# A change to a kernel

A Trainium2 kernel in raw Bass. Each change is traced through the code before it is run; then its result is given, and at the end why.

## The inputs

From the reference program:

~~~python
kernel_name = 'mk_xattn_seq_d4_seqx_r8_9da980'
~~~

The reference program's inputs, by name, type and shape:

~~~text
x: float32 [16, 128, 256]
ctx_1024: float32 [16, 128, 128]
pos_1xS: int32 [1, 128]
mask_BxS_ik0: int32 [16, 128]
mask_BxS2_bk0: bool [16, 128]
L0_xattn_ln_in_w: float32 [256]
L0_xattn_ln_post_attn_w: float32 [256]
L0_xattn_ln_post_cross_w: float32 [256]
L0_xattn_v_qkv: float32 [256, 768]
L0_xattn_l_qkv: float32 [256, 768]
L0_xattn_v_dense: float32 [256, 256]
L0_xattn_l_dense: float32 [256, 256]
L0_xattn_cq_w: float32 [256, 128]
L0_xattn_ckv_w: float32 [128, 256]
L0_xattn_cdense_w: float32 [128, 256]
L0_xattn_v_gate: float32 [256, 688]
L0_xattn_v_up: float32 [256, 688]
L0_xattn_v_down: float32 [688, 256]
L0_xattn_l_gate: float32 [256, 688]
L0_xattn_l_up: float32 [256, 688]
L0_xattn_l_down: float32 [688, 256]
L1_xattn_ln_q_g: float32 [256]
L1_xattn_ln_q_b: float32 [256]
L1_xattn_Wq: float32 [256, 1024]
L1_xattn_Wkv: float32 [128, 2048]
L1_xattn_Wo: float32 [1024, 256]
L1_xattn_attn_gate: float32 [1]
L1_xattn_ln_ff_g: float32 [256]
L1_xattn_ln_ff_b: float32 [256]
L1_xattn_W1: float32 [256, 1024]
L1_xattn_W2: float32 [1024, 256]
L1_xattn_ff_gate: float32 [1]
L2_xattn_W_mem: float32 [256, 128]
L2_xattn_W_gate: float32 [256, 512]
L2_xattn_b_gate: float32 [256]
L2_xattn_norm_w: float32 [256]
L3_xattn_W_mem: float32 [256, 128]
L3_xattn_W_gate: float32 [256, 512]
L3_xattn_b_gate: float32 [256]
L3_xattn_norm_w: float32 [256]
~~~

## The kernel

This version passes the check below. Parts that the changes do not touch are left out, as marked.

~~~python
from contextlib import ExitStack
import numpy as np
import concourse.bass as bass
from concourse import mybir
P = 128
BATCHES, SEQ, DIM, CTX = 16, 128, 256, 128
TOKENS = BATCHES * SEQ
GROUP = 4
GROUPS = BATCHES // GROUP
GT = GROUP * SEQ
FC = DIM // P
HEADS = 16
QUAD = 4
QUADS = GROUP * HEADS // QUAD
HD0, HD0C, HD1 = 16, 8, 64
# ... lines 16 to 19 left out
REST_AT = 64
# ... lines 21 to 24 left out
EPS_RMS, EPS_LN = 1e-6, 1e-5
MASKED = -3.38e38
F32, F32R, BF16, I32, U8 = (mybir.dt.float32, mybir.dt.float32r, mybir.dt.bfloat16, mybir.dt.int32,
# ... lines 28 to 33 left out
class Signal:
    def __init__(self, sem):
        self.sem, self.start, self.total, self.per_group = sem, 0, 0, 0
    def block(self, per_group, groups=GROUPS, amount=1):
        self.start += self.total
        self.per_group, self.amount = per_group * amount, amount
        self.total = self.per_group * groups
    def upto(self, g, n):
        return g * self.per_group + (self.start + n * self.amount)
# ... lines 43 to 51 left out
def build(nc, a, out):
    with ExitStack() as ctx:
        persistent(nc, ctx, a, out)
def persistent(nc, ctx, a, out):
    count = [0]
    def sb(name, shape, dt=F32, on=ctx):
        count[0] += 1
        return on.enter_context(nc.sbuf_tensor(f"{name}_{count[0]}", shape, dt))
    def signal(name):
        return Signal(ctx.enter_context(nc.semaphore(name)))
    x_t = sb("x_t", [P, FC, TOKENS])
    expert = sb("expert", [P, 2, TOKENS], BF16)
    rest_mask = sb("rest_mask", [P, TOKENS], BF16)
    keys = sb("keys", [1, TOKENS // 4], I32)
    ident = sb("ident", [P, P])
    ident_b = sb("ident_b", [P, P], BF16)
    causal = sb("causal", [P, P], BF16)
    ones_row = sb("ones_row", [1, P], BF16)
    mean_w = sb("mean_w", [P, P])
    rope = sb("rope", [P, 2, 2, SEQ])
    scales = sb("scales", [P, 9, FC])
    eps_cols = sb("eps_cols", [P, 2])
    gates = sb("gates", [P, 2])
    weights_a = sb("weights_a", [P, 8448])
    weights_b = sb("weights_b", [P, 6144])
    pair = [ctx.enter_context(nc.psum_tensor(f"pair{i}", [P, 2, GT], F32)) for i in range(4)]
# ... lines 78 to 84 stand in the diff
        scores_ready max_ready p_ready turned_ready pt_ready ctx_ready recip_ready norm_ready
        back_ready back_out mix_ready out_ready x_done act_ready hid_ready hid_free
        memt_ready mem_out bias_half xnh_ready xnl_ready high_ready low_ready wh_ready wl_ready""".split()
    s = {n: signal(n) for n in names}
# ... lines 89 to 103 left out
    at = 0
    w_qk, at = wa(at, 2, FC, 2 * DIM)
    w_v, at = wa(at, 2, FC, DIM)
    w_dense, at = wa(at, 2, FC, DIM)
    at = 0
    w_cq, at = wb(at, FC, P)
    w_ck, at = wb(at, P)
    w_cv, at = wb(at, P)
    w_cdense, at = wb(at, DIM)
    at = 0
    w_gate, at = wa(at, FC, HTILES * P)
    w_up, at = wa(at, FC, HTILES * P)
    w_down, at = wa(at, HTILES, DIM)
    at = 0
    w_q1, at = wb(at, FC, HEADS * HD1)
    w_k1, at = wb(at, HEADS * HD1)
    w_v1, at = wb(at, HEADS * HD1)
    w_o1, at = wb(at, 8, DIM)
    assert at <= 6144
    at = 0
    w_ff1, at = wa(at, FC, MLP1)
    w_ff2, at = wa(at, 8, DIM)
    fuse_w = []
    for take in (wb, wa):
        w_mem, at = take(0, DIM)
        w_g, at = take(at, 4, DIM)
        b_g, at = take(at, FC)
# ... lines 131 to 146 left out
        w.block(len(some), groups=1, amount=16)
    def load_weights(eng, n):
        for dst, src in loads[n]:
            eng.dma_start(dst, src).then_inc(w_ready[n].sem, 16)
    def weights_there(eng, n):
# ... lines 152 to 223 stand in the diff
            self.eps_col = eps_cols[:, 0:1] if bias is None else eps_cols[:, 1:2]
            self.mean_bank, self.square_bank = bank[banks[0]], bank[banks[1]]
            self.xn = sb("xn", [P, FC, GT], F32, own)
            self.dev = sb("dev", [P, GT], F32, own)
            self.tight = tight
            self.sq = self.xn if tight else sb("sq", [P, FC, GT], F32, own)
# ... lines 230 to 233 left out
        def x(self, g):
            return tok(x_t[:], g) if self.src is None else self.src[:]
        def square(self, eng, g):
            if self.bias is None:
                eng.activation(self.sq[:], self.x(g), ACT.Square).then_inc(s["sq_ready"].sem, 1)
            else:
                eng.wait_ge(s["centre_ready"].sem, s["centre_ready"].upto(g, FC))
                eng.activation(self.sq[:], self.xn[:], ACT.Square).then_inc(s["sq_ready"].sem, 1)
        def root(self, eng, g):
            n = s["mean_ready"].per_group
            eng.wait_ge(s["mean_ready"].sem, s["mean_ready"].upto(g, n))
            used = s["xn_ready" if self.tight else "rstd_ready"]
            if self.ahead:
                eng.wait_ge(used.sem, used.upto(g, 0))
            eng.activation(self.dev[:], self.square_bank, ACT.Sqrt, bias=self.eps_col).then_inc(s["dev_ready"].sem, 1)
        def mean(self, eng, g):
            for c in range(FC):
                mm = eng.matmul(self.mean_bank, mean_w[:], x_t[:, c, bass.ds(g * GT, GT)], start=c == 0, stop=c == FC - 1)
            mm.then_inc(s["mean_ready"].sem, 1)
        def tensor(self, eng, g):
            eng.wait_ge(s["sq_ready"].sem, s["sq_ready"].upto(g, 1))
            for c in range(FC):
                mm = eng.matmul(self.square_bank, mean_w[:], self.sq[:, c, :], start=c == 0, stop=c == FC - 1)
            mm.then_inc(s["mean_ready"].sem, 1)
# ... lines 258 to 266 left out
        def scaled(self, eng, g):
            eng.wait_ge(s["rstd_ready"].sem, s["rstd_ready"].upto(g, 1))
            for c in range(FC):
                src = self.xn[:, c, :] if self.bias is not None else self.x(g)[:, c]
                eng.scalar_tensor_tensor(out=self.xn[:, c, :], in0=src, scalar=scales[:, self.scale, c:c + 1],
                                         in1=self.rstd[:], op0=ALU.mult, op1=ALU.mult).then_inc(s["xn_ready"].sem, 1)
        def biased(self, eng, g):
            for c in range(FC):
                eng.wait_ge(s["xn_ready"].sem, s["xn_ready"].upto(g, c + 1))
                eng.tensor_scalar(self.xn[:, c, :], self.xn[:, c, :], scales[:, self.bias, c:c + 1], None,
                                  ALU.add).then_inc(s["xn_ready"].sem, 1)
        def pool(self, eng, g):
            eng.wait_ge(s["rstd_ready"].sem, s["rstd_ready"].upto(g, 1))
            for c in range(FC):
                eng.tensor_tensor(self.xn[:, c, :], self.xn[:, c, :], self.rstd[:], ALU.mult).then_inc(s["xn_ready"].sem, 1)
            for c in range(FC):
                eng.wait_ge(s["xn_ready"].sem, s["xn_ready"].upto(g, c + 1))
                eng.tensor_scalar(self.xn[:, c, :], self.xn[:, c, :], scales[:, self.scale, c:c + 1],
                                  scales[:, self.bias, c:c + 1], ALU.mult, ALU.add).then_inc(s["xn_ready"].sem, 1)
        def vector(self, eng, g):
            self.reciprocal(eng, g)
            self.scaled(eng, g)
            if self.bias is not None:
                self.biased(eng, g)
# ... lines 291 to 296 left out
    def split_product(eng, to, factors, start=True, stop=True):
# ... lines 298 to 304 left out
        def __init__(self, own, hd, score, bias, value, turns, unit, post, head=None):
# ... lines 306 to 425 left out
    class Split:
# ... lines 427 to 432 left out
        def high(self, eng, g, i):
# ... lines 434 to 436 left out
            eng.activation(self.parts[i][:, 0], self.src[:], ACT.Copy).then_inc(s["hi_ready"].sem, 1)
        def rest(self, eng, g, i):
            eng.wait_ge(s["hi_ready"].sem, s["hi_ready"].upto(g, i + 1))
            eng.tensor_tensor(self.res[:], self.src[:], self.parts[i][:, 0], ALU.subtract).then_inc(s["res_ready"].sem, 1)
# ... lines 441 to 450 left out
    def stack_rows(eng, stack, parts, which, part, base, rows):
        for slot, has in enumerate(SLOT_PARTS):
            if has[which] == part:
                at = base + slot * rows
                eng.dma_start(stack[at:at + rows, :, :], parts[:, part]).then_inc(s["stacked"].sem, 16)
    def residual(eng, g, banks, ready, n):
        eng.wait_ge(ready.sem, ready.upto(g, n))
        for m in range(FC):
            xs = x_t[:, m, bass.ds(g * GT, GT)]
            eng.tensor_tensor(xs, xs, banks[m], ALU.add).then_inc(s["x_done"].sem, 1)
# ... lines 461 to 463 left out
    def around(front, back=None):
        def between(eng, n, slot):
            g, at = divmod(n, QUADS)
            if back and g >= 1:
                back(eng, g - 1, at, slot)
# ... lines 469 to 481 stand in the diff
            rot = sb("rot", [P, 2, GT], F32, own)
            split = Split(own, rot, 2)
            spare_a = weights_a[0:SLOTS * HD0, 4096:4096 + HEADS * GT // 2].bitcast(BF16).rearrange("p (h n) -> p h n", h=HEADS)
            spare_b = weights_b[0:SLOTS * HD0, 1024:1024 + HEADS * GT // 2].bitcast(BF16).rearrange("p (h n) -> p h n", h=HEADS)
            q_stack = [sb("q_stack", [SLOTS * HD0, HEADS, GT], BF16, own)[:], spare_a]
            k_stack = [sb("k_stack", [SLOTS * HD0, HEADS, GT], BF16, own)[:], spare_b]
            val = sb("val", [P, 2, GROUP, HEADS, HD0 + 1], F32, own)
            mixed = sb("mixed", [P, 2, FC, GT], F32, own)
            for n, k in (("xv_ready", 1), ("xl_ready", 1), ("proj_ready", 4), ("rot_part", 8), ("rot_ready", 4),
                         ("v_ready", GROUP), ("v_out_a", GROUP // 2), ("v_out_d", GROUP // 2), ("back_out", 2 * GROUP),
# ... lines 492 to 494 left out
            s["setup_p"].block(1, 1)
            def causal_bias(eng, g, to, b):
                eng.matmul(to, ident_b[:], causal[:].unsqueeze(1).to_broadcast([P, QUAD, SEQ]), start=True, stop=False,
                           skip_group_check=True)
            def post(eng, u):
                g, b = divmod(u, GROUP)
                if b == 0 and g:
                    eng.wait_ge(s["out_ready"].sem, s["out_ready"].upto(g - 1, FC))
                src = bank[5][:, 0:FC * P].rearrange("p (c n) -> p c n", c=FC)
                for e in range(2):
                    mask = expert[:, e, u * SEQ:(u + 1) * SEQ].unsqueeze(1).to_broadcast([P, FC, SEQ])
                    eng.tensor_tensor(mixed[:, e, :, b * SEQ:(b + 1) * SEQ], src, mask, ALU.mult)\
                       .then_inc(s["back_out"].sem, 1)
            def score(g, b, h):
                cols = slice(b * SEQ, (b + 1) * SEQ)
                return q_stack[g % 2][:, h, cols], k_stack[g % 2][:, h, cols]
            att = Attention(own, HD0, score, causal_bias, lambda g, b, h: val[:, g % 2, b, h, :], FC, HEADS // QUAD, post)
            att.takes = 2
            def project(eng, g, i, half):
                if i == 0 and half == 0:
                    eng.wait_ge(s["xv_ready"].sem, s["xv_ready"].upto(g, 1))
# ... lines 516 to 522 left out
                product(eng, bank[6 + half], [(w_qk[:, e, c, col:col + P], xe[:, e, c, :])
                                              for e in range(2) for c in range(FC)]).then_inc(s["proj_ready"].sem, 1)
# ... lines 525 to 534 left out
            def mean(eng, g):
                if g:
                    eng.wait_ge(s["v_out_a"].sem, s["v_out_a"].upto(g - 1, GROUP // 2))
                norm.tensor(eng, g)
            def output(eng, g, m):
                if m == 0:
                    eng.wait_ge(s["back_out"].sem, s["back_out"].upto(g, 2 * GROUP))
                    eng.wait_ge(s["v_out_d"].sem, s["v_out_d"].upto(min(g + 1, GROUPS - 1), GROUP // 2))
                    eng.wait_ge(s["v_out_a"].sem, s["v_out_a"].upto(min(g + 1, GROUPS - 1), GROUP // 2))
# ... lines 544 to 547 left out
            def pe_front(eng, g, at, slot):
# ... lines 549 to 555 left out
                elif (at, slot) == (15, 2):
                    eng.wait_ge(s["stacked"].sem, s["stacked"].upto(g, 4 * SLOTS))
                    for out_of in (s["v_out_a"], s["v_out_d"]):
                        eng.wait_ge(out_of.sem, out_of.upto(g, GROUP // 2))
# ... lines 560 to 562 left out
            def rotated(eng, g, i, half):
                eng.wait_ge(s["proj_ready"].sem, s["proj_ready"].upto(g, 2 * i + half + 1))
                if half == 0 and (g or i):
                    eng.wait_ge(s["rot_ready"].sem, s["rot_ready"].upto(g, 2 * i))
                for k, to in enumerate((rot_c, rot_s)):
                    eng.tensor_tensor(to[:, half].rearrange("p (b n) -> p b n", n=SEQ),
                                      bank[6 + half].rearrange("p (b n) -> p b n", n=SEQ),
                                      rope[:, i, k, :].unsqueeze(1).to_broadcast([P, GROUP, SEQ]),
                                      ALU.mult).then_inc(s["rot_part"].sem, 1)
            def take_values(eng, g, b):
                eng.wait_ge(s["v_ready"].sem, s["v_ready"].upto(g, b + 1))
                to, src = val[:, g % 2, b, :, 0:HD0], bank[6 + b % 2][:, 0:DIM].rearrange("p (h d) -> p h d", h=HEADS)
                if b % 2:
                    eng.activation(to, src, ACT.Copy).then_inc(s["v_out_a"].sem, 1)
                else:
                    eng.tensor_copy(to, src).then_inc(s["v_out_d"].sem, 1)
            def add(eng, g, m):
                eng.wait_ge(s["out_ready"].sem, s["out_ready"].upto(g, m + 1))
                xs = x_t[:, m, g * GT:(g + 1) * GT]
                eng.tensor_tensor(xs, xs, bank[6 + m], ALU.add).then_inc(s["x_done"].sem, 1)
            def dve_front(eng, g, at, slot):
                if (at, slot) == (2, 2):
                    norm.reciprocal(eng, g)
                elif (at, slot) == (3, 2):
                    if g:
                        eng.wait_ge(s["xv_ready"].sem, s["xv_ready"].upto(g - 1, 1))
# ... lines 589 to 593 left out
                    take_values(eng, g, at - 12)
            def dve_back(eng, g, at, slot):
                if at in (6, 7) and slot == 2:
                    add(eng, g, at - 6)
# ... lines 598 to 603 stand in the diff
                    elif at in (10, 12):
                        split.high(eng, g, (at - 10) // 2)
                    elif at in (11, 13):
                        split.middle(eng, g, (at - 10) // 2)
# ... lines 608 to 610 left out
            with nc.Block() as block:
                @block.sync
                def _(eng):
                    for g in range(GROUPS):
                        for i, stack in enumerate((q_stack, k_stack)):
                            if g >= 2 and i == 0:
                                att.wait(eng, "scores_ready", QUADS * (g - 1))
                            for part in range(3):
                                split.part_there(eng, g, i, part)
                                for half in range(2):
                                    stack_rows(eng, stack[g % 2], split.parts[i][:, :, half, :], i, part,
# ... lines 622 to 635 stand in the diff
                                eng.wait_ge(s["hi_ready"].sem, s["hi_ready"].upto(g, i))
                                eng.wait_ge(s["res_ready"].sem, s["res_ready"].upto(g, i))
                            eng.tensor_tensor(rot[:, 0], rot_c[:, 0], rot_s[:, 1], ALU.subtract).then_inc(s["rot_ready"].sem, 1)
                            eng.tensor_tensor(rot[:, 1], rot_c[:, 1], rot_s[:, 0], ALU.add).then_inc(s["rot_ready"].sem, 1)
                            eng.wait_ge(s["rot_ready"].sem, s["rot_ready"].upto(g, 2 * i + 2))
                            split.rest(eng, g, i)
                            split.low(eng, g, i)
# ... lines 643 to 661 stand in the diff
    def cross_attention():
        with ExitStack() as own:
            norm = Norm(own, W_LN_CROSS, ahead=True)
            context = sb("context", [P, GT], F32, own)
# ... lines 666 to 668 left out
            val = sb("val", [P, 2, GROUP, HEADS, HD0C + 1], F32, own)
            gathered = sb("gathered", [P, GT], F32, own)
            for n, k in (("proj_ready", 2), ("rot_ready", 2), ("v_ready", 1), ("v_out_d", 1),
                         ("back_out", GROUP), ("out_ready", FC), ("x_done", FC)):
# ... lines 673 to 679 stand in the diff
                if b == 0 and g:
                    eng.wait_ge(s["out_ready"].sem, s["out_ready"].upto(g - 1, FC))
                eng.tensor_copy(gathered[:, b * SEQ:(b + 1) * SEQ], bank[5][:, 0:SEQ]).then_inc(s["back_out"].sem, 1)
            def score(g, b, h):
                cols = slice(b * SEQ, (b + 1) * SEQ)
                return stack[:, g % 2, 0, h, cols], stack[:, g % 2, 1, h, cols]
            att = Attention(own, HD0C, score, no_bias, lambda g, b, h: val[:, g % 2, b, h, :], 1, HEADS // QUAD, post)
# ... lines 687 to 691 left out
            def project(eng, g):
                norm.there(eng, g)
                product(eng, bank[6], [(w_cq[:, c, :], norm.xn[:, c, :]) for c in range(FC)])\
                    .then_inc(s["proj_ready"].sem, 1)
                eng.wait_ge(s["ctx_loaded"].sem, s["ctx_loaded"].upto(g, 1))
                eng.wait_ge(s["dev_ready"].sem, s["dev_ready"].upto(g, 1))
                product(eng, bank[7], [(w_ck, context[:])]).then_inc(s["proj_ready"].sem, 1)
            def output(eng, g):
                eng.wait_ge(s["back_out"].sem, s["back_out"].upto(g, GROUP))
# ... lines 701 to 712 left out
            def pe_front(eng, g, at, slot):
# ... lines 714 to 729 left out
            def add(eng, g, m):
                eng.wait_ge(s["out_ready"].sem, s["out_ready"].upto(g, m + 1))
                xs = x_t[:, m, g * GT:(g + 1) * GT]
                eng.tensor_tensor(xs, xs, bank[6 + m], ALU.add).then_inc(s["x_done"].sem, 1)
            def dve_front(eng, g, at, slot):
                if (at, slot) == (2, 2):
                    norm.reciprocal(eng, g)
                elif (at, slot) == (3, 2):
                    if g:
                        eng.wait_ge(s["proj_ready"].sem, s["proj_ready"].upto(g - 1, 1))
# ... lines 740 to 745 left out
            def take_projected(eng, g):
                if g:
                    eng.wait_ge(s["res_ready"].sem, s["res_ready"].upto(g - 1, 1))
                eng.wait_ge(s["proj_ready"].sem, s["proj_ready"].upto(g, 1))
                eng.activation(qk[:, 0], bank[6], ACT.Copy, scale=HD0C ** -0.5).then_inc(s["rot_ready"].sem, 1)
                eng.wait_ge(s["proj_ready"].sem, s["proj_ready"].upto(g, 2))
                eng.activation(qk[:, 1], bank[7], ACT.Copy).then_inc(s["rot_ready"].sem, 1)
            def act_front(eng, g, at, slot):
                if slot == 0:
                    if at == 0:
                        norm.square(eng, g)
                    elif at == 1:
                        norm.root(eng, g)
# ... lines 759 to 764 left out
            with nc.Block() as block:
                @block.sync
                def _(eng):
                    for g in range(GROUPS):
                        if g:
                            eng.wait_ge(s["v_ready"].sem, s["v_ready"].upto(g - 1, 1))
                        eng.dma_start(context[:], a["ctx"][:, g * GT:(g + 1) * GT]).then_inc(s["ctx_loaded"].sem, 16)
                        if g == 0:
                            load_weights(eng, 2)
                        if g >= 2:
                            att.wait(eng, "scores_ready", QUADS * (g - 1))
                        for part in range(3):
                            split.part_there(eng, g, 0, part)
                            for i in range(2):
                                stack_rows(eng, stack[:, g % 2, i], split.parts[0][:, :, i, :], i, part, 0, HD0C)
# ... lines 780 to 785 stand in the diff
                @block.scalar
                def _(eng):
                    eng.wait_ge(s["setup_p"].sem, s["setup_p"].upto(0, 1))
                    first_front(eng, act_front)
                    att.scalar(eng, around(act_front))
                @block.vector
                def _(eng):
                    eng.wait_ge(s["setup_p"].sem, s["setup_p"].upto(0, 1))
                    first_front(eng, dve_front)
                    att.vector(eng, around(dve_front, dve_back))
                    for m in range(FC):
                        add(eng, GROUPS - 1, m)
                @block.tensor
                def _(eng):
                    weights_there(eng, 1)
                    first_front(eng, pe_front)
                    att.tensor(eng, around(pe_front, pe_back))
                    output(eng, GROUPS - 1)
    def expert_mlp():
        with ExitStack() as own:
            norm = Norm(own, W_LN_MLP, ahead=True, tight=True)
            xn = [sb("xn_part", [P, FC, GT], F32R, own) for _ in range(2)]
            xe = [sb("xe", [P, 2, FC, GT], F32R, own) for _ in range(2)]
# ... lines 809 to 817 left out
            PIECES = ((0, 1), (1, 3), (3, MT + 1), (MT + 1, HTILES))
# ... lines 819 to 835 left out
            def pieces(n):
                a, b = PIECES[n]
                cols = (slice(None), slice(None), slice(a * P, b * P))
                rows = (slice(None), slice(a, b), slice(None))
# ... lines 840 to 844 left out
            def gated(eng, g, t):
                eng.wait_ge(s["proj_ready"].sem, s["proj_ready"].upto(g, t + 1))
# ... lines 847 to 855 left out
            def normed_high(eng, g):
                norm.there(eng, g)
                eng.wait_ge(s["xl_ready"].sem, s["xl_ready"].upto(g, 0))
                eng.wait_ge(s["xv_ready"].sem, s["xv_ready"].upto(g, 0))
                eng.activation(xn[0][:], norm.xn[:], ACT.Copy).then_inc(s["xnh_ready"].sem, 1)
# ... lines 861 to 880 left out
            def masked(eng, g, e, ready):
                mask = tok(expert[:, e, :], g).unsqueeze(1).to_broadcast([P, FC, GT])
                for part in range(2):
                    eng.tensor_tensor(xe[part][:, e], xn[part][:].bitcast(F32), mask, ALU.mult).then_inc(ready.sem, 1)
            def project(eng, g, t):
# ... lines 886 to 889 left out
                elif t == 1:
                    eng.wait_ge(s["xv_ready"].sem, s["xv_ready"].upto(g, 2))
# ... lines 892 to 904 left out
                mm.then_inc(s["proj_ready"].sem, 1)
# ... lines 906 to 915 left out
            with nc.Block() as block:
                @block.sync
                def _(eng):
                    load_weights(eng, 3)
                @block.gpsimd
                def _(eng):
                    weights_there(eng, 2)
                    def weights_low(n):
                        eng.wait_ge(s["wh_ready"].sem, s["wh_ready"].upto(0, 3 * (n + 1)))
                        for w, hi, lo in pieces(n):
                            eng.tensor_tensor(lo, w, hi.bitcast(F32), ALU.subtract).then_inc(s["wl_ready"].sem, 1)
                    def start():
                        weights_low(0)
                        weights_low(1)
                        weights_low(2)
                        eng.wait_ge(s["xnl_ready"].sem, s["xnl_ready"].upto(0, 1))
                        masked(eng, 0, 1, s["xl_ready"])
                        weights_low(3)
                    def body(g, more):
                        if more:
                            eng.wait_ge(s["xnl_ready"].sem, s["xnl_ready"].upto(g + 1, 1))
                            eng.wait_ge(s["proj_ready"].sem, s["proj_ready"].upto(g, HTILES))
                            masked(eng, g + 1, 1, s["xl_ready"])
                    ahead_over_groups(eng, start, body)
# ... lines 940 to 967 left out
                def _(eng):
# ... lines 969 to 977 left out
                    def body(g, more):
                        for t in range(1, HTILES):
# ... lines 980 to 983 left out
                            if t == 5 and more:
                                eng.wait_ge(s["proj_ready"].sem, s["proj_ready"].upto(g, 1))
                                eng.wait_ge(s["xl_ready"].sem, s["xl_ready"].upto(g, 2))
                                normed_low(eng, g + 1)
                            if t == 7 and more:
                                eng.wait_ge(s["proj_ready"].sem, s["proj_ready"].upto(g, MT + 1))
# ... lines 990 to 996 left out
                def _(eng):
                    def start():
                        norm.tensor(eng, 0)
                        project(eng, 0, 0)
                        project(eng, 0, 1)
                    def body(g, more):
                        for t in range(2, HTILES):
                            project(eng, g, t)
                            down(eng, g, t - 2)
                            if t == 3 and more:
                                norm.tensor(eng, g + 1)
                        if more:
                            project(eng, g + 1, 0)
                        down(eng, g, HTILES - 2)
                        down(eng, g, HTILES - 1)
                        if more:
                            project(eng, g + 1, 1)
                    ahead_over_groups(eng, start, body)
    def media_attention():
        TILES = HEADS * HD1 // P
        VHALF = HEADS // 2
        with ExitStack() as own:
# ... lines 1019 to 1024 left out
            val = sb("val", [P, 2, GROUP, HEADS, HD1 + 1], F32, own)
# ... lines 1026 to 1035 left out
            def score(g, b, h):
                rows, cols = slice(HD1 * (h % 2), HD1 * (h % 2) + HD1), slice(b * SEQ, (b + 1) * SEQ)
# ... lines 1038 to 1053 left out
            def project(eng, g, n):
# ... lines 1055 to 1070 left out
                product(eng, bank[6 + n % 2], f).then_inc(s["proj_ready"].sem, 1)
            def output(eng, g, m, part):
                if part == 0:
                    if m == 0:
                        eng.wait_ge(s["back_out"].sem, s["back_out"].upto(g, QUADS))
# ... lines 1076 to 1085 left out
            def pe_front(eng, g, at, slot):
# ... lines 1087 to 1099 left out
            def take(eng, g, n):
                kind, t = jobs[n]
                eng.wait_ge(s["proj_ready"].sem, s["proj_ready"].upto(g, n + 1))
                src = bank[6 + n % 2]
                if kind == "v":
                    b, half = divmod(t, 2)
                    to = val[:, g % 2, b, VHALF * half:VHALF * (half + 1), 0:HD1]
                    src = src.rearrange("p (h d) -> p h d", h=VHALF)
# ... lines 1108 to 1110 left out
                if n % 2:
                    eng.tensor_scalar(to, src, scale, None, ALU.mult).then_inc(s["proj_out_d"].sem, 1)
                else:
                    eng.activation(to, src, ACT.Copy, scale=scale).then_inc(s["proj_out_a"].sem, 1)
            def centre(eng, g):
                if g:
                    eng.wait_ge(s["proj_ready"].sem, s["proj_ready"].upto(g - 1, 2 * TILES))
                norm.centre(eng, g)
            def add(eng, g, m):
                eng.wait_ge(s["out_ready"].sem, s["out_ready"].upto(g, m + 1))
                xs = x_t[:, m, g * GT:(g + 1) * GT]
                eng.scalar_tensor_tensor(out=xs, in0=bank[6 + m], scalar=gates[:, 0:1], in1=xs, op0=ALU.mult,
                                         op1=ALU.add).then_inc(s["x_done"].sem, 1)
            def dve_front(eng, g, at, slot):
# ... lines 1125 to 1134 left out
            def act_front(eng, g, at, slot):
# ... lines 1136 to 1141 left out
            with nc.Block() as block:
                @block.sync
                def _(eng):
                    for g in range(GROUPS):
                        if g:
                            eng.wait_ge(s["proj_ready"].sem, s["proj_ready"].upto(g - 1, len(jobs)))
                        eng.dma_start(context[:], a["ctx"][:, g * GT:(g + 1) * GT]).then_inc(s["ctx_loaded"].sem, 16)
                        if g == 0:
                            load_weights(eng, 4)
                @block.gpsimd
                def _(eng):
                    eng.memset(val[:], 1.0).then_inc(s["setup_p"].sem, 1)
                    for g in range(GROUPS):
                        if g >= 2:
                            att.wait(eng, "scores_ready", QUADS * (g - 1))
                        eng.tensor_scalar(bias_row[:, g % 2], keys[:, g * GT // 4:(g + 1) * GT // 4].bitcast(U8), -1.0, -MASKED,
                                          ALU.add, ALU.mult)\
                           .then_inc(s["xl_ready"].sem, 1)
                        norm.pool(eng, g)
                @block.scalar
                def _(eng):
                    eng.wait_ge(s["setup_p"].sem, s["setup_p"].upto(0, 1))
                    first_front(eng, act_front)
                    att.scalar(eng, around(act_front))
                @block.vector
                def _(eng):
                    eng.wait_ge(s["setup_p"].sem, s["setup_p"].upto(0, 1))
                    first_front(eng, dve_front)
                    att.vector(eng, around(dve_front, dve_back))
                    for m in range(FC):
                        add(eng, GROUPS - 1, m)
                @block.tensor
                def _(eng):
                    weights_there(eng, 3)
                    first_front(eng, pe_front)
                    att.tensor(eng, around(pe_front, pe_back))
                    for m in range(FC):
                        for part in range(2):
                            output(eng, GROUPS - 1, m, part)
    def feed_forward():
        TILES = MLP1 // P
        with ExitStack() as own:
            norm = Norm(own, LNF_G, LNF_B, ahead=True)
            xn = [sb("xn_part", [P, FC, GT], F32R, own) for _ in range(2)]
# ... lines 1186 to 1189 left out
            PIECES = 4
# ... lines 1191 to 1195 left out
            def pieces(n):
                cols = (slice(None), slice(None), slice(n * MLP1 // PIECES, (n + 1) * MLP1 // PIECES))
                rows = (slice(None), slice(n * TILES // PIECES, (n + 1) * TILES // PIECES), slice(None))
# ... lines 1199 to 1202 left out
            with nc.Block() as block:
                @block.sync
                def _(eng):
                    load_weights(eng, 5)
                @block.gpsimd
                def _(eng):
                    for n in range(PIECES):
                        eng.wait_ge(s["wh_ready"].sem, s["wh_ready"].upto(0, 2 * (n + 1)))
                        for w, hi, lo in pieces(n):
                            eng.tensor_tensor(lo, w, hi.bitcast(F32), ALU.subtract).then_inc(s["wl_ready"].sem, 1)
                @block.scalar
                def _(eng):
                    weights_there(eng, 4)
                    def normed_high(g):
                        norm.there(eng, g)
                        eng.wait_ge(s["proj_ready"].sem, s["proj_ready"].upto(g, 0))
                        eng.wait_ge(s["xnl_ready"].sem, s["xnl_ready"].upto(g, 0))
                        eng.activation(xn[0][:], norm.xn[:], ACT.Copy).then_inc(s["xnh_ready"].sem, 1)
# ... lines 1221 to 1228 left out
                    def body(g, more):
                        for t in range(TILES):
                            eng.wait_ge(s["proj_ready"].sem, s["proj_ready"].upto(g, t + 1))
# ... lines 1232 to 1245 left out
                def _(eng):
                    def normed_low(g):
                        eng.wait_ge(s["xnh_ready"].sem, s["xnh_ready"].upto(g, 1))
                        eng.wait_ge(s["proj_ready"].sem, s["proj_ready"].upto(g, 0))
# ... lines 1250 to 1256 left out
                    def body(g, more):
# ... lines 1258 to 1271 left out
                        for m in range(FC):
                            xs = x_t[:, m, bass.ds(g * GT, GT)]
                            eng.scalar_tensor_tensor(out=xs, in0=bank[4 + m], scalar=gates[:, 1:2], in1=xs, op0=ALU.mult,
                                                     op1=ALU.add).then_inc(s["x_done"].sem, 1)
                    ahead_over_groups(eng, start, body)
                @block.tensor
                def _(eng):
# ... lines 1279 to 1281 left out
                    def project(g, t):
# ... lines 1283 to 1288 left out
                        split_product(eng, bank[t % 4], [([part[:, c, t * P:(t + 1) * P] for part in parts_1],
                                                          [part[:, c, :] for part in xn]) for c in range(FC)])\
                            .then_inc(s["proj_ready"].sem, 1)
# ... lines 1292 to 1314 left out
    def memory_fusion():
        LAYERS = 2
        TURNS = LAYERS * GROUPS
        with ExitStack() as own:
# ... lines 1319 to 1392 left out
            def gate_from_mix(eng, u, layer, m):
                wait(eng, "high_ready", u, 1)
                wait(eng, "low_ready", u, 1)
                split_product(eng, bank[4 + m], [([part[:, FC + c, m * P:(m + 1) * P] for part in g_parts[layer]],
                                                  [part[:, c, :] for part in mix_parts]) for c in range(FC)], start=False)\
                    .then_inc(s["proj_ready"].sem, 1)
# ... lines 1399 to 1482 left out
                def _(eng):
                    def load(u, layer):
                        wait(eng, "v_ready", u, 0)
                        eng.dma_start(context[:], a["ctx"][:, bass.ds((u - layer * GROUPS) * GT, GT)])\
                           .then_inc(s["ctx_loaded"].sem, 16)
                    def start():
                        load(0, 0)
                        load_weights(eng, 6)
                    def body(u, layer, after):
                        if after is not None:
                            load(u + 1, after)
                    over_turns(eng, start, body)
                    for g in range(GROUPS):
                        wait(eng, "x_done", TURNS - GROUPS + g, FC)
                        eng.dma_start(out[:, :, g * GT:(g + 1) * GT], x_t[:, :, g * GT:(g + 1) * GT])\
                           .then_inc(s["stores"].sem, 16)
                    eng.wait_ge(s["stores"].sem, 16 * GROUPS)
# ... lines 1500 to 1556 left out
                def _(eng):
                    def start():
                        take_values(eng, 0, 0)
                        maximum(eng, 0, 0)
                        divided(eng, 0, 0)
                        take_turned(eng, 0, 0)
                        take_mix(eng, 0, 0)
                    def body(u, layer, after):
                        more = after is not None
                        if more:
                            take_values(eng, u + 1, after)
                            maximum(eng, u + 1, after)
                            divided(eng, u + 1, after)
                        fuse(eng, u, layer, 0)
                        if more:
                            take_turned(eng, u + 1, after)
                        fuse(eng, u, layer, 1)
                        if more:
                            take_mix(eng, u + 1, after)
                        finish(eng, u, layer)
                    over_turns(eng, start, body)
# ... lines 1578 to 1668 left out
~~~

## The check

Each version is built for the chip and then run in the instruction-level simulator with its race detector on. The run must end, and the outputs must be finite and agree with the reference within bounds. A version can fail by a data race, a semaphore race, a deadlock, NaN or inf, wrong values, a read of memory that it has not written, or a refusal by the build. The simulator fills memory that was never written with NaN and refuses most reads of bytes that still belong to an earlier tile.

## Change 1, to the kernel above

~~~diff
--- before.py
+++ after.py
@@ -78,7 +78,7 @@
     bank = [pair[i // 2][:, i % 2, :] for i in range(8)]
     s_pair, t_pair, c_pair, g_pair = pair
     (W_LN_IN, W_LN_CROSS, W_LN_MLP, LNQ_G, LNQ_B, LNF_G, LNF_B, NORM2, NORM3) = range(9)
-    names = """loaded stores setup_d setup_a setup_p
+    names = """loaded x_first x_rest stores setup_d setup_a setup_p
         sq_ready mean_ready centre_ready dev_ready rstd_ready xn_ready xv_ready xl_ready
         proj_ready proj_out_d proj_out_a rot_part rot_ready hi_ready res_ready mid_ready lo_ready
         stacked v_ready v_out_a v_out_d ctx_loaded
@@ -152,72 +152,6 @@
         eng.wait_ge(w_ready[n].sem, w_ready[n].total)
     def tok(view, g):
         return view[..., bass.ds(g * GT, GT)]
-    with ExitStack() as own:
-        tt = sb("tt", [P, TOKENS], I32, own)
-        is_one = sb("is_one", [P, BATCHES, SEQ], F32, own)
-        pos_i = sb("pos_i", [P, SEQ], I32, own)
-        pos_f = sb("pos_f", [P, SEQ], F32, own)
-        pos_neg = sb("pos_neg", [P, SEQ], F32, own)
-        onehot = sb("onehot", [P, SEQ], F32, own)
-        consts = sb("consts", [P, 2 * P + 1], F32, own)
-        raw_gates = sb("raw_gates", [P, 2], F32, own)
-        s["setup_d"].block(14, 1)
-        s["setup_p"].block(4, 1)
-        s["setup_a"].block(1, 1)
-        s["loaded"].block(9, 1, 16)
-        s["proj_ready"].block(1, 1)
-        with nc.Block() as block:
-            @block.sync
-            def _(eng):
-                for dst, src in ((x_t[:], a["x"]), (tt[:], a["tt"].partition_broadcast(P)),
-                                 (consts[:], a["consts"]), (ident[:], a["ident"]),
-                                 (pos_i[:], a["pos"].partition_broadcast(P)), (keys[:], a["keys"]),
-                                 (scales[:], a["scales"]), (raw_gates[:], a["gates"].partition_broadcast(P)),
-                                 (causal[:], a["causal"])):
-                    eng.dma_start(dst, src).then_inc(s["loaded"].sem, 16)
-                load_weights(eng, 0)
-                load_weights(eng, 1)
-            @block.gpsimd
-            def _(eng):
-                eng.memset(mean_w[:], 1.0 / DIM).then_inc(s["setup_p"].sem, 1)
-                eng.memset(ones_row[:], 1.0).then_inc(s["setup_p"].sem, 1)
-                eng.memset(eps_cols[:, 0:1], EPS_RMS).then_inc(s["setup_p"].sem, 1)
-                eng.memset(eps_cols[:, 1:2], EPS_LN).then_inc(s["setup_p"].sem, 1)
-            @block.scalar
-            def _(eng):
-                eng.wait_ge(s["loaded"].sem, s["loaded"].total)
-                eng.activation(gates[:], raw_gates[:], ACT.Tanh).then_inc(s["setup_a"].sem, 1)
-            @block.vector
-            def _(eng):
-                done = [0]
-                def step(ins):
-                    done[0] += 1
-                    ins.then_inc(s["setup_d"].sem, 1)
-                    eng.wait_ge(s["setup_d"].sem, done[0])
-                eng.wait_ge(s["loaded"].sem, s["loaded"].total)
-                step(eng.tensor_copy(pos_f[:], pos_i[:]))
-                step(eng.tensor_scalar(pos_neg[:], pos_f[:], 0.0, float(SEQ), ALU.is_lt, ALU.mult))
-                step(eng.tensor_tensor(pos_f[:], pos_f[:], pos_neg[:], ALU.add))
-                step(eng.tensor_scalar(pos_f[:], pos_f[:], 0.0, float(SEQ - 1), ALU.max, ALU.min))
-                step(eng.tensor_scalar(onehot[:], pos_f[:], consts[:, 2 * P:2 * P + 1], None, ALU.is_equal))
-                step(eng.tensor_copy(ident_b[:], ident[:]))
-                step(eng.tensor_scalar(is_one[:].rearrange("p b n -> p (b n)"), tt[:], 1.0, None, ALU.is_equal))
-                vis = expert[:, 0, :].rearrange("p (b n) -> p b n", n=SEQ)
-                step(eng.tensor_tensor(vis[:, :, 0:SEQ - 1], is_one[:, :, 0:SEQ - 1], is_one[:, :, 1:SEQ], ALU.mult))
-                step(eng.memset(vis[:, :, SEQ - 1:SEQ], 0.0))
-                step(eng.tensor_scalar(expert[:, 1, :], expert[:, 0, :], -1.0, 1.0, ALU.mult, ALU.add))
-                step(eng.tensor_copy(rest_mask[0:REST_AT, :], expert[0:REST_AT, 0, :]))
-                step(eng.tensor_copy(rest_mask[REST_AT:P, :], expert[REST_AT:P, 1, :]))
-                eng.wait_ge(s["proj_ready"].sem, s["proj_ready"].upto(0, 1))
-                tables = bank[0][:, 0:2 * SEQ].rearrange("p (a n) -> p a n", a=2)
-                step(eng.tensor_scalar(rope[:, 0], tables, HD0 ** -0.5, None, ALU.mult))
-                step(eng.tensor_copy(rope[:, 1], tables))
-            @block.tensor
-            def _(eng):
-                eng.wait_ge(s["setup_d"].sem, 5)
-                eng.matmul(bank[0][:, 0:SEQ], consts[:, 0:P], onehot[:], start=True, stop=True)
-                eng.matmul(bank[0][:, SEQ:2 * SEQ], consts[:, P:2 * P], onehot[:], start=True,
-                           stop=True).then_inc(s["proj_ready"].sem, 1)
     class Norm:
         def __init__(self, own, scale, bias=None, src=None, banks=(6, 7), ahead=False, tight=False, groups=GROUPS):
             self.scale, self.bias, self.src, self.ahead = scale, bias, src, ahead
@@ -469,13 +403,100 @@
             if g + 1 < GROUPS:
                 front(eng, g + 1, at, slot)
         return between
-    def first_front(eng, front):
-        for at in range(QUADS):
+    def first_front(eng, front, start=0):
+        for at in range(start, QUADS):
             for slot in range(3):
                 front(eng, 0, at, slot)
+    def experts(eng, step, is_one, tt, b0, b1):
+        tokens = slice(b0 * SEQ, b1 * SEQ)
+        step(eng.tensor_scalar(is_one[:, b0:b1].rearrange("p b n -> p (b n)"), tt[:, tokens], 1.0, None, ALU.is_equal))
+        vis = expert[:, 0, tokens].rearrange("p (b n) -> p b n", n=SEQ)
+        step(eng.tensor_tensor(vis[:, :, 0:SEQ - 1], is_one[:, b0:b1, 0:SEQ - 1], is_one[:, b0:b1, 1:SEQ], ALU.mult))
+        step(eng.memset(vis[:, :, SEQ - 1:SEQ], 0.0))
+        step(eng.tensor_scalar(expert[:, 1, tokens], expert[:, 0, tokens], -1.0, 1.0, ALU.mult, ALU.add))
+    def set_up(norm):
+        with ExitStack() as own:
+            tt = sb("tt", [P, TOKENS], I32, own)
+            is_one = sb("is_one", [P, BATCHES, SEQ], F32, own)
+            pos_i = sb("pos_i", [P, SEQ], I32, own)
+            pos_f = sb("pos_f", [P, SEQ], F32, own)
+            pos_neg = sb("pos_neg", [P, SEQ], F32, own)
+            onehot = sb("onehot", [P, SEQ], F32, own)
+            consts = sb("consts", [P, 2 * P + 1], F32, own)
+            raw_gates = sb("raw_gates", [P, 2], F32, own)
+            s["setup_d"].block(12, 1)
+            s["setup_p"].block(8, 1)
+            s["setup_a"].block(1, 1)
+            s["loaded"].block(8, 1, 16)
+            s["x_first"].block(1, 1, 16)
+            s["x_rest"].block(1, 1, 16)
+            s["proj_ready"].block(1, 1)
+            def chain(eng, done):
+                count = [done.start]
+                def step(ins):
+                    count[0] += 1
+                    ins.then_inc(done.sem, 1)
+                    eng.wait_ge(done.sem, count[0])
+                return step
+            with nc.Block() as block:
+                @block.sync
+                def _(eng):
+                    for dst, src in ((consts[:], a["consts"]), (pos_i[:], a["pos"].partition_broadcast(P)),
+                                     (tt[:], a["tt"].partition_broadcast(P)), (ident[:], a["ident"])):
+                        eng.dma_start(dst, src).then_inc(s["loaded"].sem, 16)
+                    load_weights(eng, 0)
+                    eng.dma_start(x_t[:, :, GT:], a["x"][:, :, GT:]).then_inc(s["x_rest"].sem, 16)
+                    load_weights(eng, 1)
+                @block.gpsimd
+                def _(eng):
+                    step = chain(eng, s["setup_p"])
+                    step(eng.memset(mean_w[:], 1.0 / DIM))
+                    step(eng.memset(ones_row[:], 1.0))
+                    step(eng.memset(eps_cols[:, 0:1], EPS_RMS))
+                    step(eng.memset(eps_cols[:, 1:2], EPS_LN))
+                    eng.wait_ge(s["loaded"].sem, s["loaded"].total)
+                    experts(eng, step, is_one, tt, GROUP, BATCHES)
+                @block.scalar
+                def _(eng):
+                    eng.dma_start(x_t[:, :, 0:GT], a["x"][:, :, 0:GT]).then_inc(s["x_first"].sem, 16)
+                    for dst, src in ((scales[:], a["scales"]), (raw_gates[:], a["gates"].partition_broadcast(P)),
+                                     (causal[:], a["causal"]), (keys[:], a["keys"])):
+                        eng.dma_start(dst, src).then_inc(s["loaded"].sem, 16)
+                    eng.wait_ge(s["x_first"].sem, s["x_first"].total)
+                    norm.square(eng, 0)
+                    eng.wait_ge(s["setup_p"].sem, 4)
+                    norm.root(eng, 0)
+                    eng.wait_ge(s["loaded"].sem, s["loaded"].total)
+                    eng.activation(gates[:], raw_gates[:], ACT.Tanh).then_inc(s["setup_a"].sem, 1)
+                @block.vector
+                def _(eng):
+                    step = chain(eng, s["setup_d"])
+                    eng.wait_ge(s["loaded"].sem, s["loaded"].total)
+                    step(eng.tensor_copy(pos_f[:], pos_i[:]))
+                    step(eng.tensor_scalar(pos_neg[:], pos_f[:], 0.0, float(SEQ), ALU.is_lt, ALU.mult))
+                    step(eng.tensor_tensor(pos_f[:], pos_f[:], pos_neg[:], ALU.add))
+                    step(eng.tensor_scalar(pos_f[:], pos_f[:], 0.0, float(SEQ - 1), ALU.max, ALU.min))
+                    step(eng.tensor_scalar(onehot[:], pos_f[:], consts[:, 2 * P:2 * P + 1], None, ALU.is_equal))
+                    step(eng.tensor_copy(ident_b[:], ident[:]))
+                    experts(eng, step, is_one, tt, 0, GROUP)
+                    eng.wait_ge(s["proj_ready"].sem, s["proj_ready"].upto(0, 1))
+                    tables = bank[0][:, 0:2 * SEQ].rearrange("p (a n) -> p a n", a=2)
+                    step(eng.tensor_scalar(rope[:, 0], tables, HD0 ** -0.5, None, ALU.mult))
+                    step(eng.tensor_copy(rope[:, 1], tables))
+                    norm.vector(eng, 0)
+                @block.tensor
+                def _(eng):
+                    eng.wait_ge(s["setup_p"].sem, 4)
+                    norm.tensor(eng, 0)
+                    eng.wait_ge(s["setup_d"].sem, 5)
+                    eng.matmul(bank[0][:, 0:SEQ], consts[:, 0:P], onehot[:], start=True, stop=True)
+                    eng.matmul(bank[0][:, SEQ:2 * SEQ], consts[:, P:2 * P], onehot[:], start=True,
+                               stop=True).then_inc(s["proj_ready"].sem, 1)
     def self_attention():
         with ExitStack() as own:
             norm = Norm(own, W_LN_IN, ahead=True)
+            set_up(norm)
+            AFTER_NORM = 4
             xe = sb("xe", [P, 2, FC, GT], F32, own)
             rot_c = sb("rot_c", [P, 2, GT], F32, own)
             rot_s = sb("rot_s", [P, 2, GT], F32, own)
@@ -598,6 +619,8 @@
             def act_front(eng, g, at, slot):
                 if slot == 0:
                     if at == 0:
+                        if g == 1:
+                            eng.wait_ge(s["x_rest"].sem, s["x_rest"].total)
                         norm.square(eng, g)
                     elif at == 1:
                         norm.root(eng, g)
@@ -622,14 +645,17 @@
                                                half * SLOTS * HALF, HALF)
                 @block.gpsimd
                 def _(eng):
-                    eng.memset(val[:], 1.0).then_inc(s["setup_p"].sem, 1)
                     for g in range(GROUPS):
                         norm.there(eng, g)
                         if g:
                             eng.wait_ge(s["v_ready"].sem, s["v_ready"].upto(g - 1, GROUP))
                         for e, ready in enumerate((s["xv_ready"], s["xl_ready"])):
+                            if g == e == 0:
+                                continue
                             mask = expert[:, e, g * GT:(g + 1) * GT].unsqueeze(1).to_broadcast([P, FC, GT])
                             eng.tensor_tensor(xe[:, e], norm.xn[:], mask, ALU.mult).then_inc(ready.sem, 1)
+                        if g == 0:
+                            eng.memset(val[:], 1.0).then_inc(s["setup_p"].sem, 1)
                         for i in range(2):
                             eng.wait_ge(s["rot_part"].sem, s["rot_part"].upto(g, 4 * i + 4))
                             if g or i:
@@ -643,19 +669,21 @@
                 @block.scalar
                 def _(eng):
                     eng.wait_ge(s["setup_p"].sem, s["setup_p"].upto(0, 1))
-                    first_front(eng, act_front)
+                    first_front(eng, act_front, start=AFTER_NORM)
                     att.scalar(eng, around(act_front))
                 @block.vector
                 def _(eng):
+                    mask = expert[:, 0, 0:GT].unsqueeze(1).to_broadcast([P, FC, GT])
+                    eng.tensor_tensor(xe[:, 0], norm.xn[:], mask, ALU.mult).then_inc(s["xv_ready"].sem, 1)
                     eng.wait_ge(s["setup_p"].sem, s["setup_p"].upto(0, 1))
-                    first_front(eng, dve_front)
+                    first_front(eng, dve_front, start=AFTER_NORM)
                     att.vector(eng, around(dve_front, dve_back))
                     for m in range(FC):
                         add(eng, GROUPS - 1, m)
                 @block.tensor
                 def _(eng):
                     weights_there(eng, 0)
-                    first_front(eng, pe_front)
+                    first_front(eng, pe_front, start=AFTER_NORM)
                     att.tensor(eng, around(pe_front, pe_back))
                     for m in range(FC):
                         output(eng, GROUPS - 1, m)
@@ -673,7 +701,7 @@
                 s[n].block(k)
             s["stacked"].block(2 * SLOTS, amount=16)
             s["ctx_loaded"].block(1, amount=16)
-            s["setup_p"].block(1, 1)
+            s["setup_p"].block(3, 1)
             split.src_there = lambda eng, g, i: eng.wait_ge(s["rot_ready"].sem, s["rot_ready"].upto(g, 2))
             def post(eng, u):
                 g, b = divmod(u, GROUP)
@@ -780,6 +808,8 @@
                 @block.gpsimd
                 def _(eng):
                     eng.memset(val[:], 1.0).then_inc(s["setup_p"].sem, 1)
+                    eng.tensor_copy(rest_mask[0:REST_AT, :], expert[0:REST_AT, 0, :]).then_inc(s["setup_p"].sem, 1)
+                    eng.tensor_copy(rest_mask[REST_AT:P, :], expert[REST_AT:P, 1, :]).then_inc(s["setup_p"].sem, 1)
                     for g in range(GROUPS):
                         split.rest(eng, g, 0)
                         split.low(eng, g, 0)
~~~

### Trace

1. The diff, in order.
- Names: adds semaphores `x_first`, `x_rest`.
- Removed block: the old set-up, with one DMA of all of `x_t` on `loaded` (9 DMAs), 14 `setup_d` steps, 4 `setup_p` memsets and the `rest_mask` copies.
- `first_front` gains `start`. New `experts` covers a batch range. New `set_up(norm)` splits the `x_t` load over `x_first` and `x_rest`, runs batches 4..15 of `experts` on GpSimd, and runs the norm of group 0 (banks 6, 7) beside the rope tables (bank 0).
- `self_attention`: calls `set_up(norm)`, sets `AFTER_NORM = 4`.
- `act_front`: waits on `x_rest` at g = 1, at = 0.
- GpSimd block: skips `xe[:, 0]` for g = 0 and moves `memset(val)` behind the mask product.
- Scalar, vector, tensor blocks: `start=AFTER_NORM`; vector writes `xe[:, 0]` for g = 0.
- `cross_attention`: `setup_p` block 1 → 3; GpSimd writes `rest_mask`.

2. Counts in `set_up`. `loaded.block(8, 1, 16)` totals 128: four DMAs on sync, four on scalar. Every wait is for `loaded.total`. The Trainium skill, "DMA: Bandwidth & Descriptors", warns that partial counts on a shared semaphore prove nothing; 128 needs all eight complete. `x_first` and `x_rest` carry one DMA each, awaited at 16. `setup_d`: 6 steps, 4 in `experts`, 2 for rope = 12. `setup_p`: 4 + 4 = 8. Both start at 0, so `chain` waits 1, 2, 3 and onward. All counts match.

3. Can `setup_p >= 4` or `setup_d >= 5` be met by another increment? Each semaphore has one producing engine, and `step` waits for each increment before the next instruction issues. Value 4 is the `EPS_LN` memset, and value 5 is `onehot`. The chain also supplies the wait that "GPSIMD Engine Reference" in the Trainium skill demands between consecutive Pool instructions where one reads partitions that a different core wrote. Both waits name one event.

4. Norm of group 0 inside `set_up`.
- `square` reads `x_t[:, :, 0:512]` after `wait_ge(s["x_first"].sem, ...)`, since `bias` is None. `sq_ready` becomes 1.
- Tensor waits `setup_p >= 4` for `mean_w`, then `sq_ready.upto(0, 1)`, writes bank 7, and `mean_ready` becomes 1.
- `root` follows `setup_p >= 4` for `eps_cols`, waits `mean_ready.upto(0, n)` and `rstd_ready.upto(0, 0)` = 0, then reads bank 7.
- `scaled` waits `rstd_ready`. It reads `x_t` through the chain x_first → square → matmul → root, and `scales` after `loaded.total`.

The `block` calls for these signals and the body of `reciprocal` are in left-out lines. `Norm(...)` is built before `set_up(norm)`, and the self-attention list is printed only in part. On the printed lines each read has its wait.

5. Cycles in `set_up`? Tensor needs `setup_p` 4 (memsets with no wait before them) and `sq_ready` (needs `x_first` only), then `setup_d` 5 (needs `loaded`). Scalar issues all its DMAs before its first wait. Vector waits `proj_ready`, which tensor gives after `setup_d` 5. No engine waits on a later step of its own waiter.

6. PSUM. TensorE writes bank 0 while ScalarE may read bank 7; these belong to `pair0` and `pair3`. Vector reads bank 0 after `proj_ready.upto(0, 1)`. The banks differ, so nothing collides.

7. `experts` on two engines. Vector covers tokens 0..511 and `is_one[:, 0:4]`; GpSimd covers tokens 512..2047 and `is_one[:, 4:16]`. The writes are disjoint, and the shifted read `1:SEQ` stays inside a batch; both engines read `tt`, in different columns. All operands are in SBUF, and GpSimd touches no PSUM. Whether Pool accepts `is_equal` on an I32 input, the Trainium skill does not say; this stays an open risk for the build.

8. Waits lost with the removed block. The old scalar and vector waits on `loaded.total` covered all of `x_t` and the `expert` masks. The masks are now written by chained steps that complete before the block ends. `x_t[:, :, 512:]` lands on `x_rest`. Its first reader is `square` for g = 1 behind the new wait; g = 2, 3 follow on the same sequencer. `scaled` and `add` for g ≥ 1 sit behind `rstd_ready` and `out_ready`, both downstream of that `square`. The rest of `x_t` is covered.

9. Freed set-up memory. The `own` of `set_up` closes before `xe`, `rot_c` and `val` are allocated, so these may reuse its bytes. DMAs into `tt`, `pos_i`, `consts` and `raw_gates` are on `loaded`, awaited in full. Scalar's last instruction, Tanh from `raw_gates`, had no wait on `setup_a` before the change either, and the old block freed its tiles at the same kind of boundary. What the end of a `Block` orders is not stated, so no fault follows from printed lines.

10. New vector write of `xe[:, 0]`. It reads `norm.xn`, written by `scaled` as vector's last two instructions in `set_up`. No `norm.there` precedes it. "VectorE: DVE Perf Modes" in the Trainium skill warns that a same-engine read after write needs a semaphore. Only the block boundary lies between them. The kernel leans on that boundary at every stage: `cross_attention` scalar reads `x_t` after waiting on `setup_p` alone, while vector's last `add` wrote it in the block before. This is the sole cover, and it is not a printed wait. `xv_ready` stays at one increment a group: vector gives 1, GpSimd gives 2, 3, 4.

11. Can `xv_ready >= 1` be met by GpSimd? Its g = 1 increment follows `v_ready.upto(0, GROUP)`, from tensor work that follows `project` and its wait on `xv_ready.upto(0, 1)`. Vector's increment is therefore first. Overwriting `xn` for g = 1 at slot (3, 2) waits `xv_ready.upto(0, 1)`, which is now vector's product. Does that cover GpSimd's read of `xn` for `xe[:, 1]`? Vector first waits `setup_p.upto(0, 1)` = 8 + 1 = 9, the `val` memset issued after that read. The lines after the `xv_ready` wait (589 to 593) are left out.

12. Moved memset. GpSimd reaches it after `norm.there(eng, 0)`, already met in `set_up`, so value 9 arrives without help from scalar or vector. `take_values` writes `val` after that wait on both engines. No cycle forms.

13. `start=4`. Printed fronts below 4 are `square` (0), `root` (1), `reciprocal` (2, 2) and the scaling at (3, 2), all now done in `set_up`. The slots of `pe_front` and the remainder of both other fronts are left out, so whether a projection sits below 4 cannot be read.

14. Cross-attention. `setup_p` starts at 8 + 1 = 9 with total 3; `upto(0, 1)` = 10. Three Pool instructions increment with no wait between them. Can 10 come from a `rest_mask` copy? Each core takes the instructions in FIFO order and the memset covers all 128 partitions, so no copy completes on all cores before it. The next block starts at 12. No printed line reads `rest_mask`; its readers are left out. Start partition 64 is a quadrant boundary.

15. Weighing. No fault is certain on the printed lines. The possible ones, by order of meeting: a build refusal of `is_equal` on GpSimd, a race on `norm.xn` across the block boundary, and a `rest_mask` reader inside `cross_attention`. The riskiest new access with a printed guard is the read of `x_t[:, :, 512:]`, closed by `eng.wait_ge(s["x_rest"].sem, s["x_rest"].total)`. The forecast is a pass.

Verdict before the run: it passes the check (chance of passing: 62 in 100).

### Result

The version failed with a data race.

~~~text
RaceCondition: Serialization hazard (Pool instruction with Q7 core 4 writing SBUF partitions 64-79 then Pool instruction with Q7 core 0 writing SBUF partitions 64-79): the earlier instruction is Pool instruction #54 and engine Pool is only synchronized with Pool instructions through #53 when the current instruction issues; two Q7 cores both reading, or both writing, the same 16 SBUF partitions at the same time can corrupt data and hang the Pool engine (seen on trn2 hardware). Make the Pool engine wait for the earlier instruction's completion before it issues the current one.
Earlier instruction:
I-2953 :  PL Memset out=[dt.float32@val_53_set:[[1152, 128], [1, 1152]]] mode=Const constant=1065353216  update:S[setup_p]++1
Current instruction:
I-2955 :  PL TensorCopy out=[dt.bfloat16@rest_mask_3_set+131072:[[2048, 64], [1, 2048]]] in=[dt.bfloat16@expert_2_set+264192:[[4096, 64], [1, 2048]]]  update:S[setup_p]++1
~~~

## Trying a fix

The message names two Pool instructions in the `cross_attention` block. The memset of `val` covers 128 partitions, so Q7 core 4 writes partitions 64-79. The copy into `rest_mask[REST_AT:P, :]` starts at partition 64, where cores are counted from the operand's start, so core 0 writes 64-79. The change put both copies behind the memset with no wait; Pool is synchronized only through #53, and the memset is #54. That the tensors differ does not help. The same slip follows: `split.rest` comes next, likely on all partitions, again giving 64-79 to core 4. A repair that keeps these instructions on GpSimd in this order must therefore have a wait or an explicit drain on both sides of the second copy. Waiting after every `setup_p` increment, at 10, 11 and 12, also orders the later increments behind the one that other engines await.

~~~diff
--- before.py
+++ after.py
@@ -809,6 +809,9 @@
                 def _(eng):
                     eng.memset(val[:], 1.0).then_inc(s["setup_p"].sem, 1)
+                    eng.wait_ge(s["setup_p"].sem, s["setup_p"].upto(0, 1))
                     eng.tensor_copy(rest_mask[0:REST_AT, :], expert[0:REST_AT, 0, :]).then_inc(s["setup_p"].sem, 1)
+                    eng.wait_ge(s["setup_p"].sem, s["setup_p"].upto(0, 2))
                     eng.tensor_copy(rest_mask[REST_AT:P, :], expert[REST_AT:P, 1, :]).then_inc(s["setup_p"].sem, 1)
+                    eng.wait_ge(s["setup_p"].sem, s["setup_p"].upto(0, 3))
                     for g in range(GROUPS):
                         split.rest(eng, g, 0)
~~~

`setup_p` enters this block at 9, so the waits are for 10, 11 and 12, each met by Pool's own preceding instruction. The memset is complete before core 0 moves to partitions 64-79, and the second copy is complete before `split.rest` issues. No other engine is awaited, so no cycle forms, and no count or space changes. The remaining risk is a fault further on that the first hid, such as an early reader of `rest_mask` in left-out lines. A pass is likely. Chance of passing: 86 in 100.

The patched version passed the check.

The pass confirms that waits at 10, 11 and 12 clear the reported hazard; the patched version was not run on a chip. The three run together, so none is proven alone; that the wait at 12 is needed rests on the left-out lines that give the partitions of the tiles of `split`. For the reported pair the wait at 10 is not needed: the wait at 11 counts the memset too, and the memset and the first copy both start at partition 0. The patch cures the fault and keeps the copies on GpSimd, giving up any overlap of these Pool instructions with each other and with `split.rest`. No other printed place needs the mend.

## Why change 1 failed

Two Q7 cores must not write the same 16 partitions at once; the rule comes from the message, and the Trainium skill, "GPSIMD Engine Reference", agrees that consecutive Pool instructions are no barrier. Before the change these copies ran on VectorE, each inside `step`. On trn2 such an overlap has been seen to corrupt data and hang the engine; whether the cores meet depends on timing, and the failing version was not run on a chip.

The trace in hindsight. Step 14 went wrong. It noted "Three Pool instructions increment with no wait between them", asked only which increment meets value 10, and closed with "Start partition 64 is a quadrant boundary". It tacitly took it that different tensors cannot conflict or that one core serves a given set of partitions in every instruction. Step 3 had cited the Pool warning for `set_up`, yet step 14 did not apply it. The printed code showed the pattern: copies moved from chained VectorE steps to Pool, unchained, one starting at `REST_AT` = 64 behind instructions that start at partition 0.

The counts 128, 12, 8, 9, 10 and 12 hold. Step 1 lists bank 6 for the norm of group 0; with `bias` None the printed lines write only bank 7. Step 8 says that the old waits on `loaded.total` covered the `expert` masks; for the masks they covered only the loaded `tt`, and VectorE's chained steps wrote the masks. Step 10 names vector's last `add` as the writer of what scalar reads in `cross_attention` after `setup_p` alone; that `add` writes group 3, while `norm.square(eng, 0)` reads group 0, which an earlier `add` wrote. Step 15's "No fault is certain on the printed lines" falls with step 14: the memset, both copies and their partitions are printed. Step 15's suspects did not cause the failure: the patched version keeps `is_equal` on GpSimd, the read of `norm.xn` with no printed wait, and the copies in `cross_attention`, and it passed. That pass settles nothing about the chip.

To carry over. When a change moves or adds a GpSimd compute instruction, compare the start partitions of its operands with those of the Pool instructions before and after it. Where two instructions both read or both write the same 16 partitions from different start partitions, or one reads what another core wrote in the other, a completion wait or an explicit drain must order them; for two reads or two writes this holds even where the tensors differ.
